# A change to a kernel

A Trainium2 kernel in raw Bass. Each change is traced through the code before it is run; then its result is given, and at the end why.

## The inputs

From the reference program:

~~~python
kernel_name = 'mk_xattn_ffn_d2_seqx_r4_4f4fe9'
~~~

The reference program's inputs, by name, type and shape:

~~~text
x: float32 [16, 256, 256]
ctx_1024: float32 [16, 256, 256]
L0_xattn_Wk: float32 [256, 256]
L0_xattn_Wv: float32 [256, 256]
L0_xattn_bv: float32 [256]
L0_xattn_Wq: float32 [256, 256]
L0_xattn_bq: float32 [256]
L0_xattn_Wo: float32 [256, 256]
L0_xattn_bo: float32 [256]
L0_ffn_ln_g: float32 [256]
L0_ffn_ln_b: float32 [256]
L0_ffn_wq: float32 [256, 256]
L0_ffn_wk: float32 [256, 256]
L0_ffn_wv: float32 [256, 256]
L0_ffn_wo: float32 [256, 256]
L0_ffn_gate_w: float32 [8, 256]
L0_ffn_w1: float32 [8, 256, 1024]
L0_ffn_b1: float32 [8, 1024]
L0_ffn_w2: float32 [8, 1024, 256]
L0_ffn_b2: float32 [8, 256]
L1_xattn_Wq: float32 [256, 256]
L1_xattn_bq: float32 [256]
L1_xattn_Wk: float32 [256, 256]
L1_xattn_bk: float32 [256]
L1_xattn_Wv: float32 [256, 256]
L1_xattn_bv: float32 [256]
L1_ffn_wq: float32 [256, 256]
L1_ffn_bq: float32 [256]
L1_ffn_wk: float32 [256, 256]
L1_ffn_bk: float32 [256]
L1_ffn_wv: float32 [256, 256]
L1_ffn_bv: float32 [256]
L1_ffn_wo: float32 [256, 256]
L1_ffn_bo: float32 [256]
L1_ffn_ln1_g: float32 [256]
L1_ffn_ln1_b: float32 [256]
L1_ffn_ln2_g: float32 [256]
L1_ffn_ln2_b: float32 [256]
L1_ffn_wr: float32 [256, 8]
L1_ffn_w1: float32 [8, 256, 1024]
L1_ffn_b1: float32 [8, 1024]
L1_ffn_w2: float32 [8, 1024, 256]
L1_ffn_b2: float32 [8, 256]
~~~

## The kernel

This version passes the check below. Parts that the changes do not touch are left out, as marked.

~~~python
from contextlib import ExitStack
from itertools import product as product_of
import concourse.bass as bass
from concourse import mybir
F32 = mybir.dt.float32
F32R = mybir.dt.float32r
I32 = mybir.dt.int32
ALU = mybir.AluOpType
ACT = mybir.ActivationFunctionType
AX = mybir.AxisListType.X
P = 128
EPS = 1e-5
SLOT = 32
# ... lines 14 to 16 left out
C_SEL, C_HALF, C_EPS, C_FIRST, C_BASE, C_TRI, C_IDENT, C_PAST, C_ID, C_ALL = 8, 12, 16, 20, 28, 36, 164, 292, 296, 328
ROW = 256 + 4
def now(eng, value):
    eng.compute_val(value)
    return value
def wait_first(eng, static, sem, value):
    value = now(eng, value)
    eng.wait_ge(*static)
    eng.wait_ge(sem, value)
class Events:
    def __init__(self, sem, names):
        self.sem, self.names, self.done = sem, names.split(), []
    def start(self, eng):
        eng.sem_inc(self.sem, 1)
# ... lines 31 to 34 left out
    def tick(self, name):
        assert self.names[len(self.done) % len(self.names)] == name, (self.names, self.done, name)
        self.done.append(name)
        return self.sem, 1
class Heads:
    def __init__(self, name, width, D, sem):
        self.width = width
        self.nh = SLOT // width
        self.slots = D // SLOT
# ... lines 44 to 53 left out
        self.rows = sem(f"{name}_rows")
# ... lines 55 to 107 left out
def layers(nc, a, out, scratch, sem, ident, ones, cst, logits, bank):
    B, S, D = a["x"].shape
    NE, _, FD = a["L0_ffn_w1"].shape
    DC, FC = D // P, FD // P
    assert S == 2 * P and DC == 2 and FC == 8 and B % NE == 0
    x_d = a["x"].rearrange("b (t p) d -> b p t d", p=P)
    ctx_d = a["ctx_1024"].rearrange("b (t p) d -> b p t d", p=P)
    res_d = out[0:B * S, :].rearrange("(b t p) d -> b p t d", p=P, t=2)
    tok_d = scratch["tokens"].rearrange("(b t p) d -> b p t d", p=P, t=2)
    w1_d = a["L0_ffn_w1"].rearrange("e (c p) f -> e p c f", p=P)
    w2_d = a["L0_ffn_w2"].rearrange("e (f p) d -> e p f d", p=P)
    with ExitStack() as stack:
        def sb(name, shape, dt=F32):
            return stack.enter_context(nc.sbuf_tensor(name, shape, dt))
        def tile(name, dt=F32):
            return sb(name, [P, 2, D], dt)
        MA, WA, MC, WvC = tile("MA"), tile("WA"), tile("MC"), tile("WvC")
        wB = {n: tile(f"wB_{n}") for n in ("wq", "wk", "wv", "wo")}
        wD = {n: tile(f"wD_{n}") for n in ("wq", "wk", "wv", "wo")}
        wr = sb("wr", [P, DC, NE])
        cols, b1T = sb("cols", [P, 24]), sb("b1T", [P, B, FC])
        rowA, rowbvC, rowu, rowbvD, rowboD, rowg2, rowb2 = (
            sb(n, [P, 1, D]) for n in ("rowA", "rowbvC", "rowu", "rowbvD", "rowboD", "rowg2", "rowb2"))
        qkbias = sb("qkbias", [P, 4])
        bqbk = sb("bqbk", [P, 1])
        X0, CX, XB, X1, X1c, Yc, X2, X3, XF, N, Y, YB = (
            tile(n) for n in ("X0", "CX", "XB", "X1", "X1c", "Yc", "X2", "X3", "XF", "N", "Y", "YB"))
        nT, cxT, qT, PR, pT, cT, AOT, XFT, H2, RES = (
            tile(n) for n in ("nT", "cxT", "qT", "PR", "pT", "cT", "AOT", "XFT", "H2", "RES"))
# ... lines 137 to 144 left out
        HT = sb("HT", [P, FC, 2 * P])
        KS = HT[:, :, :].rearrange("p (c g) t -> p c g t", c=DC)
        KSs = HT
        QS = {8: sb("QS0", [P, 8, D], F32R), 16: sb("QS1", [P, 8, D], F32R)}
        KM = {8: sb("KM0", [P, 8, 4, D], F32R), 16: sb("KM1", [P, 8, 2, D], F32R)}
        MX, MH, MT = sb("MX", [P, 2, 2, 4]), sb("MH", [P, 2, 2, 4], F32R), sb("MT", [P, 2, 2, P])
        PT = sb("PT", [P, 8, 2, D])
        VA = {w: sb(f"VA{w}", [P, 2, D // w * (w + 1) + SLOT - w - 1]) for w in (8, 16)}
        OS = sb("OS", [P, 8, D])
        rh = sb("rh", [P, 4, 4, 4])
        raw = {n: PT[:, i, :, :] for i, n in enumerate(("WqA", "WkA", "WvA", "WoA", "WqC", "WkC"))}
        vecs, b1rows = OS[0:24, 0, 0:P], OS[:, 1, 0:P]
        PART_RESTS = {"k": (False, False, True), "q": (False, True, False)}
        def stacked(width, w, part, g):
            stack_ = KS if w == "k" else QS[width][:, :, :].rearrange("p (c g) t -> p c g t", c=DC)
# ... lines 160 to 167 stand in the diff
            return bank[b][:, :].rearrange("p (c t) -> p c t", c=2)
        def row(t):
            return t[:, :, :].broadcast_to([P, 2, D])
        COLS = ["L0_xattn_bv", "L0_xattn_bq", "L0_ffn_ln_g", "L0_ffn_ln_b", "L1_xattn_bq", "L1_xattn_bk",
                "L1_ffn_bq", "L1_ffn_bk", "L1_ffn_ln1_g", "L1_ffn_ln1_b",
                "L1_ffn_ln2_g", "L1_ffn_ln2_b"]
        NV = 2 * len(COLS)
# ... lines 175 to 181 stand in the diff
        STACKED, RESTED = 16 * (PARTS - 1) * 4, 16 * 4
        h0, h1 = Heads("h0", 8, D, sem), Heads("h1", 16, D, sem)
        pe = {"A": Events(sem("pe_A"), "nT cxT qT s pT cT o"),
              "B1": Events(sem("pe_B1"), "nT k q v"), "HB": Events(sem("pe_HB"), "os0 os1 os2 os3"),
              "B2": Events(sem("pe_B2"), "aoT wo xfT f0 f1 f2 f3 y"),
              "C": Events(sem("pe_C"), "nT cxT qT self s pT cT o"),
              "D1": Events(sem("pe_D1"), "nT k q v"), "HD": Events(sem("pe_HD"), "os0 os1"),
              "D2": Events(sem("pe_D2"), "aoT wo nT lg")}
        dve = {"A": Events(sem("dve_A"), "bn mv uw n cxT max nb pT rs x"),
               "B1": Events(sem("dve_B1"), "bn mv uw y n kl ql v"), "HB": Events(sem("dve_HB"), "rh0 os0 rh1 os1 rh2 os2 rh3 os3"),
               "B2": Events(sem("dve_B2"), "aoT xf xfT x"),
               "C": Events(sem("dve_C"), "bn mv uw n cxT c0 c max mxs mxc nb z rs diag pT x"),
               "D1": Events(sem("dve_D1"), "bn mv uw y n kl ql v"), "HD": Events(sem("dve_HD"), "rh0 os0 rh1 os1"),
               "D2": Events(sem("dve_D2"), "aoT xp bn mv uw n h2T lg")}
        pool = {"A": Events(sem("pool_A"), "r xb"), "B1": Events(sem("pool_B1"), "r"), "HB": Events(sem("pool_HB"), "x1 y"),
                "B2": Events(sem("pool_B2"), "xb"), "C": Events(sem("pool_C"), "r xb prT"), "D1": Events(sem("pool_D1"), "r yb"),
                "D2": Events(sem("pool_D2"), "r g h2 res")}
        act = {"A": Events(sem("act_A"), "nT qT exp cT"), "B1": Events(sem("act_B1"), "zT kh qh mask0 mask1"),
               "B2": Events(sem("act_B2"), "f0 f1 f2 f3"), "C": Events(sem("act_C"), "nT qT exp pn cT"),
               "D1": Events(sem("act_D1"), "zT kh qh mask0 mask1")}
        def wait(eng, table, part, rnd, name):
            eng.wait_ge(table[part].sem, table[part].at(rnd, name))
# ... lines 204 to 219 stand in the diff
            def load_x(b):
                sp.dma_start(X0[:, :, :], x_d[b]).then_inc(s_x, 16)
            def load_cx(b, s):
                sp.dma_start(CX[:, :, :], ctx_d[b]).then_inc(s, 16)
            def load_w(b):
                e = now(sp, b % NE)
                sp.dma_start(W1[:, :, :], w1_d[e]).then_inc(s_w, 16)
                sp.dma_start(W2[:, :, :], w2_d[e]).then_inc(s_w, 16)
                sp.dma_start(B2[:, 0, :], a["L0_ffn_b2"][e].partition_broadcast(P)).then_inc(s_w, 16)
            def ready(table, part, rnd, name):
# ... lines 230 to 245 stand in the diff
                    now(sp, b)
                    ready(act, part, b, w + "h")
                    for part_, rest in enumerate(PART_RESTS[w]):
                        for g in range(4) if not rest else ():
                            dst, src = stacked(width, w, part_, g)
                            sp.dma_start(dst, src).then_inc(s_stack[s, w], 16)
                now(sp, b)
                ready(dve, part, b, "ql")
                for g in range(4):
                    dst, src = stacked(width, "q", PART_RESTS["q"].index(True), g)
                    sp.dma_start(dst, src).then_inc(s_rests[s, "q"], 16)
            def lin1(b):
                first = isinstance(b, int) and b == 0
                yield from idle(6)
                if not first:
                    ready(pe, "A", b, "cT")
                    load_cx(now(sp, b - 1), s_cxC)
# ... lines 263 to 270 left out
                stacks("B1", "B", 8, b)
                yield
                yield
            def lin2(b, more):
                yield from idle(6)
                if not (isinstance(b, int) and b == B - 1):
                    nb = now(sp, b + 1)
# ... lines 278 to 283 left out
                if more:
                    nb = now(sp, b + 2)
                    load_cx(nb, s_cxA)
                    load_x(nb)
                elif b == B - 2:
                    load_cx(B - 1, s_cxC)
                yield
                yield from idle(3)
                stacks("D1", "D", 16, b)
                yield
                yield
# ... lines 295 to 300 stand in the diff
                yield
# ... lines 302 to 334 stand in the diff
                yield
                yield from idle(5)
                power("B1", b)
                yield
                yield from idle(2)
                rests("B1", "B", 8, b)
                yield
                yield
            def heads_b(b):
                yield from idle(HEADS_B - 1)
                if not (isinstance(b, int) and b == 0):
# ... lines 346 to 350 left out
            def lin2(b, more):
# ... lines 352 to 354 left out
                g.tensor_tensor(XB[:, :, :], X1c[:, :, :], row(B2), ALU.add).then_inc(*pool["B2"].tick("xb"))
# ... lines 356 to 360 left out
                g.tensor_tensor(XB[:, :, :], X2[:, :, :], row(rowbvC), ALU.add).then_inc(*pool["C"].tick("xb"))
                yield
                yield
                ready(act["C"].sem, act["C"].at(b, "qT"))
                g.tensor_tensor(prT[:, :, :], qT[:, :, :], nT[:, :, :], ALU.mult).then_inc(*pool["C"].tick("prT"))
# ... lines 366 to 370 left out
                g.tensor_tensor(YB[:, :, :], YD[:, :, :], row(rowboD), ALU.add).then_inc(*pool["D1"].tick("yb"))
# ... lines 372 to 376 left out
            def post(b, last):
# ... lines 378 to 381 left out
                ready(dve["D2"].sem, dve["D2"].at(b, "n"))
                g.tensor_tensor(H2[:, :, :], N[:, :, :], row(rowg2), ALU.mult).then_inc(*pool["D2"].tick("g"))
                ready(pool["D2"].sem, pool["D2"].at(b, "g"))
                g.tensor_tensor(H2[:, :, :], H2[:, :, :], row(rowb2), ALU.add).then_inc(*pool["D2"].tick("h2"))
                g.tensor_tensor(RES[:, :, :], X3[:, :, :], XP[:, :, :], ALU.add).then_inc(*pool["D2"].tick("res"))
                yield
                yield from idle(2)
            schedule(g.Fori, B, lin1, lin2, post, heads_b, lambda b: idle(HEADS_D), lambda b: None, lambda b: None)
# ... lines 390 to 395 stand in the diff
                for c in range(2):
                    for r in range(2):
                        i = t.transpose(halves(b)[:, c, r * P:(r + 1) * P], src[:, r, c * P:(c + 1) * P], ident)
                return i
            def product(b, lhsT, rhs, m=2, last=True):
                for o in range(m):
                    for c in range(2):
                        i = mm(halves(b)[:, o, :], lhsT[:, c, o * P:(o + 1) * P], rhs[:, c, :], start=c == 0, stop=last and c == 1)
                return i
            t.transpose(bank[0][:, 0:NV], vecs, ident[0:NV, 0:NV])
            t.transpose(bank[1][:, 0:P], b1rows, ident).then_inc(s_setpe, 1)
            turn(2, raw["WoA"]).then_inc(s_setpe, 1)
            turn(3, raw["WqC"]).then_inc(s_setpe, 1)
            turn(4, raw["WkC"]).then_inc(s_setpe, 1)
            product(5, raw["WqA"], raw["WkA"]).then_inc(s_setpe, 1)
            t.wait_ge(s_set, 4)
            product(6, raw["WvA"], nT).then_inc(s_setpe, 1)
            product(7, qT, cxT).then_inc(s_setpe, 1)
            for o in range(2):
                for c in range(2):
                    mm(bank[0][:, NV + o:NV + 1 + o], raw["WkA"][:, c, o * P:(o + 1) * P], col("L0_xattn_bq", c), start=c == 0, stop=c == 1)
                for c in range(2):
                    i = mm(bank[0][:, NV + 2 + o:NV + 3 + o], cxT[:, c, o * P:(o + 1) * P], col("L1_xattn_bq", c), start=c == 0, stop=c == 1)
            i.then_inc(s_setpe, 1)
            for c in range(2):
                i = mm(bank[1][:, 0:1], col("L1_xattn_bq", c).broadcast_to([P, P]), col("L1_xattn_bk", c), start=c == 0, stop=c == 1)
            i.then_inc(s_setpe, 1)
            for c in range(2):
                i = mm(bank[2][:, 0:D], col("L0_xattn_bv", c).broadcast_to([P, P]), nT[:, c, :], start=c == 0, stop=c == 1)
            i.then_inc(s_setpe, 1)
            for c in range(2):
# ... lines 427 to 432 stand in the diff
                V, K, Q, per = VA[h.width], KM[h.width], QS[h.width], h.width + 1
                base = {n: now(t, b * v) for n, v in dict(scored=h.slots * h.units, head=h.heads, slot=h.slots, group=h.groups).items()}
                for i, p in product_of(range(h.slots + 3), range(h.pairs)):
                    if (i, p) == (0, 0):
                        wait(t, act, before, b, "mask0")
                        t.wait_ge(s_stack[s, "q"], b * STACKED + STACKED)
                        t.wait_ge(s_rests[s, "q"], b * RESTED + RESTED)
                    if (i, p) == (h.slots // 2, 0):
                        wait(t, act, before, b, "mask1")
                    if i < h.slots:
                        for u in range(2 * p, 2 * p + 2):
# ... lines 444 to 447 left out
                            mm(halves(n % 2), Q[0:MROW, i, r * P:(r + 1) * P], K[0:MROW, i, 2 * pair:2 * pair + 2, :], start=True, stop=True).then_inc(h.scored, 1)
                    if 1 <= i <= h.slots and p == 0:
                        t.wait_ge(h.parted, base["slot"] + i)
                        if i >= 2:
                            t.wait_ge(h.rows, base["slot"] + (i - 1))
# ... lines 453 to 455 left out
                    if 2 <= i <= h.slots + 1:
                        slot = i - 2
                        if p == 0:
                            t.wait_ge(h.rows, base["slot"] + (slot + 1))
                        for j in range(2 * p, 2 * p + 2):
# ... lines 461 to 463 left out
                            for kc in range(2):
                                x = mm(halves(2 + n % 2)[:, kc, :], K[:, slot, j, kc * P:(kc + 1) * P], Q[:, slot, :], start=True, stop=True)
# ... lines 466 to 490 left out
            def lin1(b):
                yield from idle(2)
                if isinstance(b, int) and b < 2:
# ... lines 494 to 499 left out
                turn(6, N).then_inc(*E.tick("nT"))
                t.wait_ge(s_cxA, b * 16 + 16)
                turn(7, CX).then_inc(*E.tick("cxT"))
                yield
                wait(t, act, "A", b, "nT")
                product(6, MA, nT).then_inc(*E.tick("qT"))
                yield
                wait(t, act, "A", b, "qT")
                wait(t, dve, "A", b, "cxT")
                product(7, qT, cxT).then_inc(*E.tick("s"))
# ... lines 510 to 517 left out
                product(6, cT, WA).then_inc(*E.tick("o"))
# ... lines 519 to 522 left out
                turn(7, N).then_inc(*E.tick("nT"))
                yield
                wait(t, act, "B1", b, "zT")
                product(7, wB["wk"], zT).then_inc(*E.tick("k"))
                product(6, wB["wq"], zT).then_inc(*E.tick("q"))
                yield
                wait(t, dve, "B1", b, "ql")
                product(6, zT, wB["wv"]).then_inc(*E.tick("v"))
                yield
            def lin2(b, more):
                E = pe["B2"]
                if isinstance(b, int) and b == 0:
                    wait(t, dve, "B1", 1, "v")
                elif final(b):
# ... lines 537 to 542 left out
                product(7, AOT, wB["wo"]).then_inc(*E.tick("wo"))
# ... lines 544 to 558 left out
                for r in range(2):
                    for f in range(FC):
                        x = mm(halves(7)[:, r, :], HT[:, f, r * P:(r + 1) * P], W2[:, f, :], start=f == 0, stop=f == FC - 1)
# ... lines 562 to 568 left out
                turn(6, N).then_inc(*E.tick("nT"))
                t.wait_ge(s_cxC, b * 16 + 16)
                turn(7, CX).then_inc(*E.tick("cxT"))
                yield
                wait(t, act, "C", b, "nT")
                product(6, MC, nT).then_inc(*E.tick("qT"))
                yield
                wait(t, pool, "C", b, "prT")
                wait(t, dve, "C", b, "cxT")
                for r in range(2):
                    for c in range(2):
                        x = mm(bank[7][:, r:r + 1], prT[:, c, r * P:(r + 1) * P], ones[:, 0:1], start=c == 0, stop=c == 1)
                x.then_inc(*E.tick("self"))
                product(6, qT, cxT).then_inc(*E.tick("s"))
# ... lines 583 to 587 left out
                for o in range(2):
                    for c in range(2):
                        mm(halves(6)[:, o, :], CX[:, c, o * P:(o + 1) * P], pT[:, c, :], start=c == 0, stop=False)
                    for r in range(2):
                        x = mm(halves(6)[:, o, r * P:(r + 1) * P], N[:, r, o * P:(o + 1) * P], diag[:, r, :], start=False, stop=r == 1)
# ... lines 593 to 595 left out
                product(7, cT, WvC).then_inc(*E.tick("o"))
# ... lines 597 to 600 left out
                turn(6, N).then_inc(*E.tick("nT"))
                yield
                wait(t, act, "D1", b, "zT")
                product(6, wD["wk"], zT).then_inc(*E.tick("k"))
                product(7, wD["wq"], zT).then_inc(*E.tick("q"))
                yield
                wait(t, dve, "D1", b, "ql")
                product(7, zT, wD["wv"]).then_inc(*E.tick("v"))
                yield
            def post(b, last):
# ... lines 611 to 613 left out
                elif last:
# ... lines 615 to 620 left out
                product(7, AOTD, wD["wo"]).then_inc(*E.tick("wo"))
                yield
                yield
                wait(t, dve, "D2", b, "n")
                turn(6, N).then_inc(*E.tick("nT"))
                yield
                wait(t, dve, "D2", b, "h2T")
                for r in range(2):
                    for c in range(2):
                        x = mm(bank[7][:, r * NE:(r + 1) * NE], H2T[:, c, r * P:(r + 1) * P], wr[:, c, :], start=c == 0, stop=c == 1)
                x.then_inc(*E.tick("lg"))
                yield
# ... lines 633 to 665 stand in the diff
                    x = v.bn_stats(bn[:, r, :], X[:, r, :])
                x.then_inc(*E.tick("bn"))
                wait_first(v, (s_cst, 2), E.sem, E.at(b, "bn"))
                for r in range(2):
                    x = v.bn_aggr(mv[:, r, :], bn[:, r, :])
                x.then_inc(*E.tick("mv"))
                wait(v, dve, part, b, "mv")
                v.tensor_scalar(uw[:, 0:2], mv[:, :, 1], EPS, None, ALU.add)
                v.tensor_scalar(uw[:, 2:4], mv[:, :, 1], 1.0 + EPS, EPS * EPS, ALU.mult, ALU.add).then_inc(*E.tick("uw"))
            def norm(dst, X, k):
                for r in range(2):
                    x = v.tensor_scalar(dst[:, r, :], X[:, r, :], mv[:, r, 0:1], rr[:, k + r:k + r + 1], ALU.subtract, ALU.mult)
                return x
            def take(part, bnk, dst, b, name):
                wait(v, pe, part, b, name)
                v.tensor_copy(dst[:, :, :], halves(bnk)).then_inc(*dve[part].tick(name))
            def rests(part, b, qbank, kbank, bias):
                for n, bnk, head, rest, name in (("k", kbank, KH, KL, "L1_ffn_bk"), ("q", qbank, QH, QL, "L1_ffn_bq")):
                    wait(v, act, part, b, n + "h")
                    if bias:
                        for c in range(2):
                            x = v.scalar_tensor_tensor(rest[:, c, :], halves(bnk)[:, c, :], col(name, c), head[:, c, :].bitcast(F32), ALU.add, ALU.subtract)
                    else:
                        x = v.tensor_tensor(rest, halves(bnk), head.bitcast(F32), ALU.subtract)
                    x.then_inc(*dve[part].tick(n + "l"))
            def values(part, b, w, bnk, bias):
                wait(v, pe, part, b, "v")
                for r in range(2):
                    dst = VA[w][:, r, 0:D // w * (w + 1)].rearrange("p (h d) -> p h d", d=w + 1)[:, :, 0:w]
                    src = halves(bnk)[:, r, :].rearrange("p (h d) -> p h d", d=w)
                    if bias:
                        x = v.tensor_tensor(dst, src, rowbvD[:, 0, :].rearrange("p (h d) -> p h d", d=w), ALU.add)
                    else:
                        x = v.tensor_copy(dst, src)
                x.then_inc(*dve[part].tick("v"))
            def heads(part, h, b):
                E, Q = dve[part], QS[h.width]
                base = {n: now(v, b * k) for n, k in dict(scored=h.slots * h.units, slot=h.slots).items()}
                for i, p in product_of(range(h.slots + 3), range(h.pairs)):
                    if i < h.slots:
                        for u in range(2 * p, 2 * p + 2):
# ... lines 707 to 709 left out
                            v.tensor_reduce(MX[:, i % 2, r, 2 * pair:2 * pair + 2], halves(n % 2), AX, ALU.max).then_inc(h.maxed, 1)
                    if 1 <= i <= h.slots and p == 0:
                        v.wait_ge(h.turned, base["slot"] + i)
                        v.tensor_copy(Q[MROW:P, i - 1, :], bank[5][MROW:P, 0:D]).then_inc(h.rows, 1)
                    if i < h.slots and p == h.pairs - 1:
# ... lines 715 to 724 left out
                for q in range(h.groups // 2):
# ... lines 726 to 729 left out
                    wait(v, dve, part, b, f"rh{q}")
                    v.tensor_tensor(AO[h.width][:, r, half * per:(half + 1) * per].rearrange("p (g j d) -> p g j d", g=4, j=4), ps[:, :, :, 0:h.width],
                                    rh[:, q, :, :].unsqueeze(3).broadcast_to([P, 4, 4, h.width]), ALU.mult).then_inc(*E.tick(f"os{q}"))
                    yield
            def lin1(b):
                E = dve["A"]
                v.wait_ge(s_x, b * 16 + 16)
                moments("A", X0, b)
# ... lines 738 to 744 stand in the diff
                wait(v, pe, "A", b, "s")
                v.tensor_reduce(st[:, 0:2], halves(7), AX, ALU.max).then_inc(*E.tick("max"))
                wait(v, dve, "A", b, "max")
                v.tensor_scalar(st[:, 2:4], st[:, 0:2], -float(D) ** -0.5, None, ALU.mult).then_inc(*E.tick("nb"))
                yield
                take("A", 6, pT, b, "pT")
                v.reciprocal(st[:, 6:8], st[:, 4:6]).then_inc(*E.tick("rs"))
                yield
# ... lines 753 to 757 left out
                for r in range(2):
                    x = v.scalar_tensor_tensor(X1[:, r, :], halves(6)[:, r, :], st[:, 6 + r:7 + r], XB[:, r, :], ALU.mult, ALU.add)
# ... lines 760 to 771 left out
                values("B1", b, 8, 6, False)
                yield
            def lin2(b, more):
# ... lines 775 to 780 left out
                v.tensor_tensor(XF[:, :, :], halves(7), Yc[:, :, :], ALU.add).then_inc(*E.tick("xf"))
# ... lines 782 to 787 left out
                v.tensor_tensor(X2[:, :, :], halves(7), XB[:, :, :], ALU.add).then_inc(*E.tick("x"))
# ... lines 789 to 795 left out
                take("C", 7, cxT, b, "cxT")
                yield
                wait(v, dve, "C", b, "n")
                for r in range(2):
                    x = v.tensor_tensor_reduce(out=PR[:, r, :], in0=N[:, r, :], in1=rowu[:, 0, :], scale=1.0, scalar=0.0,
                                               op0=ALU.mult, op1=ALU.add, accum_out=st[:, 10 + r:11 + r])
                x.then_inc(*E.tick("c0"))
                wait(v, dve, "C", b, "c0")
                v.tensor_scalar(st[:, 10:12], st[:, 10:12], bqbk[:, 0:1], None, ALU.add).then_inc(*E.tick("c"))
                yield
                wait(v, pe, "C", b, "s")
                v.tensor_reduce(st[:, 0:2], halves(6), AX, ALU.max).then_inc(*E.tick("max"))
# ... lines 808 to 810 left out
                v.tensor_tensor(st[:, 12:14], st[:, 12:14], st[:, 10:12], ALU.add).then_inc(*E.tick("mxc"))
# ... lines 812 to 815 left out
                v.tensor_tensor(st[:, 14:16], st[:, 4:6], st[:, 8:10], ALU.add).then_inc(*E.tick("z"))
# ... lines 817 to 828 left out
                for r in range(2):
                    x = v.scalar_tensor_tensor(X3[:, r, :], halves(7)[:, r, :], st[:, 6 + r:7 + r], XB[:, r, :], ALU.mult, ALU.add)
# ... lines 831 to 842 left out
                values("D1", b, 16, 7, True)
                yield
            def post(b, last):
# ... lines 846 to 850 left out
                v.tensor_tensor(XP[:, :, :], halves(7), YB[:, :, :], ALU.add).then_inc(*E.tick("xp"))
# ... lines 852 to 857 left out
                wait(v, pe, "D2", b, "nT")
                for c in range(2):
                    x = v.tensor_scalar(H2T[:, c, :], halves(6)[:, c, :], col("L1_ffn_ln2_g", c), col("L1_ffn_ln2_b", c), ALU.mult, ALU.add)
# ... lines 861 to 865 left out
            schedule(v.Fori, B, lin1, lin2, post, lambda b: heads("HB", h0, b), lambda b: heads("HD", h1, b), lambda b: None, lambda b: None)
        @block.scalar
        def _(s_):
            s_.wait_ge(s_set, NSET)
            for events in act.values():
                events.start(s_)
            def take(part, bnk, dst, b, name, tick=None):
                wait(s_, pe, part, b, name)
                s_.activation(dst[:, :, :], halves(bnk), ACT.Copy).then_inc(*act[part].tick(tick or name))
            def take_cols(part, bnk, dst, b, name, tick, scale=None, bias=None):
                wait(s_, pe, part, b, name)
                for c in range(2):
                    kw = {} if scale is None else {"scale": col(scale, c)}
                    x = s_.activation(dst[:, c, :], halves(bnk)[:, c, :], ACT.Identity, bias=bias(c), **kw)
                x.then_inc(*act[part].tick(tick))
            def masks(part, s, w, b):
                s_.wait_ge(s_stack[s, "k"], b * STACKED + STACKED)
                s_.wait_ge(s_rests[s, "k"], b * RESTED + RESTED)
                for half in range(2):
                    for j in range(SLOT // w):
                        x = s_.activation(KM[w][0:MROW, 4 * half:4 * half + 4, j, :], KSs[0:MROW, 4 * half:4 * half + 4, :], ACT.Copy,
                                          scale=cst[0:MROW, C_MASK[w] + j:C_MASK[w] + j + 1])
                    x.then_inc(*act[part].tick(f"mask{half}"))
            def heads(n_steps, h, b):
                base = {n: now(s_, b * k) for n, k in dict(head=h.heads, group=h.groups).items()}
# ... lines 891 to 893 left out
                for i, p in product_of(range(h.slots + 3), range(h.pairs)):
                    for j in range(2 * p, 2 * p + 2) if 2 <= i <= h.slots + 1 else ():
# ... lines 896 to 899 left out
                        s_.activation(PT[:, n % 8, :, :], halves(2 + n % 2), ACT.Exp, scale=h.scale).then_inc(h.exp, 1)
# ... lines 901 to 903 left out
                yield from idle(n_steps - (h.slots + 3) * h.pairs)
            def lin1(b):
                yield from idle(2)
                take("A", 6, nT, b, "nT")
                yield
                take_cols("A", 6, qT, b, "qT", "qT", bias=lambda c: qkbias[:, c:c + 1])
                yield
                wait(s_, dve, "A", b, "nb")
                for r in range(2):
                    x = s_.activation(PR[:, r, :], halves(7)[:, r, :], ACT.Exp, bias=st[:, 2 + r:3 + r], scale=float(D) ** -0.5, accum_out=st[:, 4 + r:5 + r])
# ... lines 914 to 919 left out
                take_cols("B1", 7, zT, b, "nT", "zT", "L0_ffn_ln_g", lambda c: col("L0_ffn_ln_b", c))
# ... lines 921 to 925 left out
            def lin2(b, more):
                yield from idle(3)
                for k in range(4):
                    for f in (2 * k, 2 * k + 1):
                        if f % 2 == 0:
                            wait_first(s_, (s_set, NSET), pe["B2"].sem, pe["B2"].at(b, f"f{k}"))
                        x = s_.activation(HT[:, f, :], halves(7 - k % 2)[:, f % 2, :], ACT.Gelu, bias=b1T[:, bass.ts(b, 1), f])
# ... lines 933 to 936 left out
                take("C", 6, nT, b, "nT")
                yield
                take_cols("C", 6, qT, b, "qT", "qT", bias=lambda c: qkbias[:, 2 + c:3 + c])
                yield
                wait(s_, dve, "C", b, "nb")
                for r in range(2):
                    x = s_.activation(PR[:, r, :], halves(6)[:, r, :], ACT.Exp, bias=st[:, 2 + r:3 + r], accum_out=st[:, 4 + r:5 + r])
# ... lines 944 to 952 left out
                take_cols("D1", 6, zT, b, "nT", "zT", "L1_ffn_ln1_g", lambda c: col("L1_ffn_ln1_b", c))
# ... lines 954 to 958 left out
            schedule(s_.Fori, B, lin1, lin2, lambda b, last: idle(POST), lambda b: heads(HEADS_B, h0, b), lambda b: heads(HEADS_D, h1, b),
                     lambda b: masks("B1", "B", 8, b), lambda b: masks("D1", "D", 16, b))
def experts(nc, a, out, scratch, sem, ident, ones, cst, logits, bank):
    B, S, D = a["x"].shape
    T = B * S
    NE, _, FD = a["L1_ffn_w1"].shape
    NT, DC, FC = T // P, D // P, FD // P
    CAP = -(-T // 4)
# ... lines 967 to 969 left out
    NH = CAP // HALF
    assert NH == 2
    w1_d = a["L1_ffn_w1"].rearrange("e (c p) f -> e p c f", p=P)
    w2_d = a["L1_ffn_w2"].rearrange("e (f p) d -> e p f d", p=P)
    tok_d = scratch["tokens"].rearrange("(n p) d -> n p d", p=P)
    slots_d = scratch["slots"].rearrange("(e h r p) d -> (e h) p r d", h=NH, r=HT4, p=P)
    with ExitStack() as stack:
        def sb(name, shape, dt=F32):
            return stack.enter_context(nc.sbuf_tensor(name, shape, dt))
# ... lines 979 to 985 left out
        pay = sb("pay", [P, NT, ROW - D])
        RING = 8
        tk = sb("tk", [P, RING, ROW])
# ... lines 989 to 993 left out
        b1rows, b1T = sb("b1rows2", [NE * FC, P]), sb("b1T2", [P, NE, FC])
        xg = [sb(f"xg{i}", [P, HT4, ROW]) for i in range(2)]
# ... lines 996 to 1000 left out
        rows_ = [sb(f"rows{i}", [P, HT4], I32) for i in range(2)]
# ... lines 1002 to 1016 left out
        def pieces(i):
            for W, parts in ((W1[i], W1S[i]), (W2[i], W2S[i])):
                n = W.shape[1] // 2
# ... lines 1020 to 1025 left out
        def _(sp):
            sp.dma_start(b1rows[:, :], a["L1_ffn_b1"].rearrange("e (f p) -> (e f) p", p=P)).then_inc(s_ld, 16)
            for e in range(NE):
                sp.dma_start(B2[:, e, :], a["L1_ffn_b2"][e].partition_broadcast(P)).then_inc(s_ld, 16)
# ... lines 1030 to 1037 left out
            for i in range(2):
                sp.dma_start(xg[i][:, :, :], slots_d[i]).then_inc(s_xg[i], 16)
# ... lines 1040 to 1042 left out
            with sp.Fori(0, NE // 2) as k:
                ahead = [now(sp, (k * 4 + j + 2) % (NE * NH)) for j in range(4)]
                turned = [now(sp, 1 + (k * 4 + (j + 1))) for j in range(4)]
                known = [now(sp, (k * 4 + (j + 1)) * 3) for j in range(4)]
                split = [now(sp, (k + 1) * PIECES), now(sp, (k + 2) * PIECES)]
                nxt = [now(sp, (k * 2 + 3 + i) % NE) for i in range(2)]
                for j in range(4):
                    sp.wait_ge(s_xt, turned[j])
                    sp.wait_ge(s_meta, known[j])
                    sp.dma_start(xg[j % 2][:, :, :], slots_d[ahead[j]]).then_inc(s_xg[j % 2], 16)
# ... lines 1053 to 1062 left out
        def _(g):
            g.dma_start(out[T:T + P, :], cst[:, 0:D]).then_inc(s_add, 16)
            g.wait_ge(s_routed, 1)
            for n in range(NT):
                g.wait_ge(s_tk[n % RING], 16 * (n // RING + 1))
                g.wait_ge(s_pay, n + 1)
                for put in (put1, put2):
                    g.indirect_dma_start(out=scratch["slots"], out_offset=bass.IndirectOffsetOnAxis(ap=put[:, n:n + 1], axis=0),
# ... lines 1071 to 1073 left out
            with g.Fori(0, NE // 2) as k:
                for j in range(4):
                    for r in range(HT4):
                        n = (k * 4 + j) * HT4 + r
                        before = now(g, n * 16 + 16)
# ... lines 1079 to 1082 left out
                        g.indirect_dma_start(out=out, out_offset=bass.IndirectOffsetOnAxis(ap=rows_[j % 2][:, r:r + 1], axis=0),
                                             in_=yo[j % 2][:, r, :], in_offset=None,
                                             bounds_check=T + P - 1, oob_is_err=True, compute_op=ALU.add).then_inc(s_add, 16)
        @block.tensor
        def _(t):
# ... lines 1088 to 1091 left out
            for i, m in enumerate((m1, m2)):
                t.wait_ge(s_ex, 1 + i)
                mm(bank[2 * i][:, 0:NT * NE], cst[:, C_TRI:C_TRI + P], flat(m), start=True, stop=True)
                mm(bank[2 * i + 1][:, 0:NT * NE], ones, flat(m), start=True, stop=True).then_inc(s_cum, 1)
# ... lines 1096 to 1105 left out
            with t.Fori(0, NE // 2) as k:
                for j in range(4):
# ... lines 1108 to 1113 left out
                    for f in range(FC):
# ... lines 1115 to 1117 left out
                        for n, (p, q) in enumerate(TERMS):
# ... lines 1119 to 1124 left out
                    for half in range(HT4 // 2):
                        for f in range(FC):
                            if half == 0:
                                t.wait_ge(s_hl, u * FC + (f + 5))
                            for r in (2 * half, 2 * half + 1):
                                for n, (p, q) in enumerate(TERMS):
# ... lines 1131 to 1135 left out
        def _(s_):
# ... lines 1137 to 1150 left out
            with s_.Fori(0, NE // 2) as k:
                for j in range(4):
                    u, e, other = k * 4 + j, k * 2 + j // 2, 1 - j // 2
                    piece = pieces(other)
                    for f in range(FC):
                        free = now(s_, u * FC + (f + 1))
                        wait_first(s_, (s_bt, 1), s_h, u * FC + (f + 1))
                        s_.wait_ge(s_hl, free)
                        s_.activation(hid[:, f % 4, :], bank[HB[f % 4]][:, :], ACT.Relu, bias=b1T[:, bass.ds(e, 1), f]).then_inc(s_hid, 1)
# ... lines 1160 to 1166 left out
        def _(v):
# ... lines 1168 to 1172 left out
            def each(x):
                return x[:, :].unsqueeze(2).broadcast_to([P, NT, NE])
            def const(c):
                return cst[:, c:c + NE].unsqueeze(1).broadcast_to([P, NT, NE])
# ... lines 1177 to 1180 left out
            def first_max(src, m, dst):
                link(tt(A(eq), A(src), each(m), ALU.is_equal))
                link(tt(A(key), A(eq), const(C_FIRST), ALU.mult))
                link(v.tensor_reduce(kx[:, :], A(key), AX, ALU.max))
                link(tt(A(dst), A(key), each(kx), ALU.is_equal))
# ... lines 1186 to 1188 left out
            link(v.scalar_tensor_tensor(A(l2), A(m1), -3.0e38, A(logits), ALU.mult, ALU.add))
# ... lines 1190 to 1193 left out
            link(v.tensor_reduce(zs[:, :], A(pr), AX, ALU.add))
# ... lines 1195 to 1197 left out
            v.tensor_copy(b1T[:, :, :].rearrange("p e f -> p (e f)"), bank[7][:, 0:NE * FC])
            def places(i, m, loc, first_total):
# ... lines 1200 to 1202 left out
                link(sc(A(loc), view(2 * i), -1.0, None, ALU.add))
                link(v.tensor_copy(A(run), A(tot)))
                src, dst, step = run, cum, 1
                while step < NT:
                    v.tensor_copy(dst[:, 0:step, :], src[:, 0:step, :])
                    link(tt(dst[:, step:NT, :], src[:, step:NT, :], src[:, 0:NT - step, :], ALU.add))
                    src, dst, step = dst, src, 2 * step
                link(tt(loc[:, 1:NT, :], loc[:, 1:NT, :], src[:, 0:NT - 1, :], ALU.add))
                if first_total is not None:
                    link(tt(A(loc), A(loc), first_total[:, :, :].broadcast_to([P, NT, NE]), ALU.add))
                return src
            def use(m, loc, t_, g_, f_, put):
                link(v.scalar_tensor_tensor(A(keep), A(loc), float(CAP), A(m), ALU.is_lt, ALU.mult))
                link(v.tensor_reduce(g_[:, :], A(keep), AX, ALU.add))
                link(tt(A(key), A(keep), A(pr), ALU.mult))
                link(v.tensor_reduce(t_[:, :], A(key), AX, ALU.add))
                link(sc(A(key), A(loc), float(CAP - 1), None, ALU.min))
                link(tt(A(key), A(key), const(C_BASE), ALU.add))
                link(tt(A(key), A(key), A(m), ALU.mult))
                link(v.tensor_reduce(f_[:, :], A(key), AX, ALU.add))
                link(sc(w[:, :], g_[:, :], -float(NE * CAP), float(NE * CAP), ALU.mult, ALU.add))
                link(tt(w[:, :], w[:, :], f_[:, :], ALU.add))
                link(v.tensor_copy(put[:, :], w[:, :]))
            src = places(0, m1, loc1, None)
            total1 = sb("total1", [P, 1, NE])
            link(v.tensor_copy(total1[:, :, :], src[:, NT - 1:NT, :]))
# ... lines 1229 to 1232 left out
            link(tt(den[:, :], t1[:, :], t2[:, :], ALU.add))
# ... lines 1234 to 1242 left out
            for n, piece in enumerate(pieces(0)):
                split(0, piece, n + 1)
            v.tensor_copy(pay[:, :, 0], cst[:, C_ID:C_ID + NT])
# ... lines 1246 to 1248 left out
            for n in range(NT):
                if n >= RING:
                    v.wait_ge(s_sc[n % RING], 32 * (n // RING))
                v.tensor_copy(tk[:, n % RING, D:ROW], pay[:, n, :]).then_inc(s_pay, 1)
# ... lines 1253 to 1260 left out
            with v.Fori(0, NE // 2) as k:
                for j in range(4):
# ... lines 1263 to 1265 left out
                    v.scalar_tensor_tensor(where[b][:, :], xg[b][:, :, D], 0.0, cst[:, C_PAST:C_PAST + HT4], ALU.is_equal, ALU.mult)
# ... lines 1267 to 1272 left out
                    v.tensor_tensor(gate[b][:, :], gate[b][:, :], xg[b][:, :, D + 3], ALU.add).then_inc(s_meta, 1)
# ... lines 1274 to 1282 left out
                    for r in range(HT4):
                        v.wait_ge(s_y, 1 + u * HT4 + (r + 1))
                        v.tensor_tensor(yo[b][:, r, :], bank[YB[r]][:, 0:D], B2[:, bass.ds(e, 1), :].squeeze(1), ALU.add).then_inc(s_yb, 1)
                        v.wait_ge(s_yb, 1 + u * HT4 + (r + 1))
                        v.tensor_scalar(yo[b][:, r, :], yo[b][:, r, :], gate[b][:, r:r + 1], None, ALU.mult).then_inc(s_yv, 1)
def program(nc, a, out):
    B, S, D = a["x"].shape
    T, NE = B * S, a["L1_ffn_w1"].shape[0]
    CAP = -(-T // 4)
    scratch = {n: nc.dram_tensor(f"{n}_dram", shape, F32, kind="Internal").ap()
               for n, shape in (("tokens", (T, D)), ("slots", (NE * CAP, ROW)))}
    with ExitStack() as stack:
        def sem(name):
            return stack.enter_context(nc.semaphore(name))
        cst_t = stack.enter_context(nc.sbuf_tensor("cst", [P, C_ALL], F32))
        ones_t = stack.enter_context(nc.sbuf_tensor("ones", [P, P], F32))
        logits = stack.enter_context(nc.sbuf_tensor("logits", [P, T // P, NE], F32))
        bank = [stack.enter_context(nc.psum_tensor(f"bank{i}", [P, 512], F32)) for i in range(8)]
        ident, ones = cst_t[:, C_IDENT:C_IDENT + P], ones_t[:, :]
        layers(nc, a, out, scratch, sem, ident, ones_t, cst_t, logits, bank)
        experts(nc, a, out, scratch, sem, ident, ones, cst_t, logits, bank)
_UNUSED = ("L0_ffn_gate_w",)
def constants(NE, CAP, T):
# ... lines 1306 to 1321 left out
def kernel(**inputs):
# ... lines 1323 to 1329 left out
    B, S, D = named["x"].shape
# ... lines 1331 to 1338 left out
~~~

## The check

Each version is built for the chip and then run in the instruction-level simulator with its race detector on. The run must end, and the outputs must be finite and agree with the reference within bounds. A version can fail by a data race, a semaphore race, a deadlock, NaN or inf, wrong values, a read of memory that it has not written, or a refusal by the build. The simulator fills memory that was never written with NaN and refuses most reads of bytes that still belong to an earlier tile. The race detector takes semaphore waits and drains, with what follows from them, as order. Queue order serves between TensorE's matmuls and transposes, except in the row-tile case below; on another engine it does not order a compute instruction's write after an earlier compute instruction's read, whatever the distance. It also counts as data races, when nothing orders them, two engines on one PSUM bank and 32-partition quadrant, reads included; two matmuls from different row tiles of one tiling mode into one bank and quadrant; and two Pool instructions in which different Q7 cores both read or both write the same 16 partitions, the cores being counted from each operand's start partition. A wait on an engine's compute instruction covers its earlier compute instructions. Most reads of SBUF or PSUM bytes last written under another tensor's name are refused, padding included.

## Change 1, to the kernel above

~~~diff
--- before.py
+++ after.py
@@ -160,8 +160,9 @@
             src = {"k": (KH, KL), "q": (QH, QL)}[w][PART_RESTS[w][part]]
             return (stack_[part * SLOT:(part + 1) * SLOT, :, g, :].bitcast(F32),
                     src[g * SLOT:(g + 1) * SLOT, :, :].bitcast(F32))
-        slots_d = scratch["slots"].rearrange("(n p r) d -> n p (r d)", p=P, r=4)
-        NZERO = 16 * slots_d.shape[0]
+        slots_d = scratch["slots"].rearrange("(n p r) d -> n p r d", p=P, r=4)
+        assert slots_d.shape[0] == B
+        zeros = sb("zeros", [P, 1, ROW])
         def final(b):
             return isinstance(b, int) and b == B - 1
         def halves(b):
@@ -175,7 +176,7 @@
         def col(name, c):
             i = 2 * COLS.index(name) + c
             return cols[:, i:i + 1]
-        s_load, s_zero, s_cst, s_setpe, s_set = (sem(n) for n in ("s_load", "s_zero", "s_cst", "s_setpe", "s_set"))
+        s_const, s_load, s_rest, s_zero, s_cst, s_setpe, s_set = (sem(n) for n in ("s_const", "s_load", "s_rest", "s_zero", "s_cst", "s_setpe", "s_set"))
         s_x, s_cxA, s_cxC, s_w, s_store = (sem(n) for n in ("s_x", "s_cxA", "s_cxC", "s_w", "s_store"))
         s_stack = {(s, w): sem(f"s_stack_{w}{s}") for s in "BD" for w in "kq"}
         s_rests = {(s, w): sem(f"s_rests_{w}{s}") for s in "BD" for w in "kq"}
@@ -204,16 +205,17 @@
         block = stack.enter_context(nc.Block())
         rows = lambda n: a[n].rearrange("(c p) d -> p c d", p=P)
         loads = [(raw[n], rows(f"L0_xattn_{n[:2]}" if n[2] == "A" else f"L1_xattn_{n[:2]}")) for n in raw]
-        loads += [(WvC[:, :, :], rows("L1_xattn_Wv"))]
-        loads += [(w[n][:, :, :], rows(f"{layer}_ffn_{n}")) for w, layer in ((wB, "L0"), (wD, "L1")) for n in w]
-        loads.append((wr[:, :, :], rows("L1_ffn_wr")))
         loads += [(vecs[2 * i:2 * i + 2, :], a[n].rearrange("(c p) -> c p", p=P)) for i, n in enumerate(COLS)]
         loads += [(b1rows[r * NE * FC:(r + 1) * NE * FC, :], a["L0_ffn_b1"].rearrange("e (f p) -> (e f) p", p=P)) for r in range(B // NE)]
-        loads += [(t[:, 0, :], a[n].partition_broadcast(P)) for t, n in (
-            (rowA, "L0_xattn_bo"), (rowbvC, "L1_xattn_bv"), (rowbvD, "L1_ffn_bv"), (rowboD, "L1_ffn_bo"),
+        loads.append((rowA[:, 0, :], a["L0_xattn_bo"].partition_broadcast(P)))
+        rest_loads = [(wB[n][:, :, :], rows(f"L0_ffn_{n}")) for n in wB]
+        rest_loads += [(WvC[:, :, :], rows("L1_xattn_Wv"))]
+        rest_loads += [(wD[n][:, :, :], rows(f"L1_ffn_{n}")) for n in wD]
+        rest_loads.append((wr[:, :, :], rows("L1_ffn_wr")))
+        rest_loads += [(t[:, 0, :], a[n].partition_broadcast(P)) for t, n in (
+            (rowbvC, "L1_xattn_bv"), (rowbvD, "L1_ffn_bv"), (rowboD, "L1_ffn_bo"),
             (rowg2, "L1_ffn_ln2_g"), (rowb2, "L1_ffn_ln2_b"))]
-        loads.append((cst[:, :], a["constants"]))
-        NLOAD = 16 * len(loads)
+        NLOAD, NREST = 16 * len(loads), 16 * len(rest_loads)
         NSET = 11
         @block.sync
         def _(sp):
@@ -230,16 +232,14 @@
                 value = now(sp, table[part].at(rnd, name))
                 sp.wait_ge(s_cst, 1)
                 sp.wait_ge(table[part].sem, value)
+            sp.dma_start(cst[:, :], a["constants"]).then_inc(s_const, 16)
             load_x(0)
             load_cx(0, s_cxA)
             for dst, src in loads:
                 sp.dma_start(dst, src).then_inc(s_load, 16)
+            for dst, src in rest_loads:
+                sp.dma_start(dst, src).then_inc(s_rest, 16)
             load_w(0)
-            sp.wait_ge(s_cst, 1)
-            zeros = HT[:, :, :].rearrange("p f t -> p (f t)")
-            for i in range(slots_d.shape[0]):
-                sp.dma_start(slots_d[i], zeros[:, 0:4 * ROW]).then_inc(s_zero, 16)
-            sp.wait_ge(s_zero, NZERO)
             sp.sem_inc(s_store, 16)
             def stacks(part, s, width, b):
                 for w in "kq":
@@ -295,6 +295,7 @@
             def post(b, last):
                 yield from idle(2)
                 ready(pool, "D2", b, "h2")
+                sp.dma_start(slots_d[now(sp, b)], zeros[:, :, :].broadcast_to([P, 4, ROW])).then_inc(s_zero, 16)
                 sp.dma_start(tok_d[now(sp, b)], H2[:, :, :]).then_inc(s_store, 16)
                 ready(pool, "D2", b, "res")
                 sp.dma_start(res_d[now(sp, b)], RES[:, :, :]).then_inc(s_store, 16)
@@ -302,33 +303,34 @@
                 yield from idle(2)
             schedule(sp.Fori, B, lin1, lin2, post, lambda b: idle(HEADS_B), lambda b: idle(HEADS_D), lambda b: None, lambda b: None)
             sp.wait_ge(s_store, 16 + B * 32)
+            sp.wait_ge(s_zero, B * 16)
         @block.gpsimd
         def _(g):
             def ready(sem_, value):
                 wait_first(g, (s_cst, 1), sem_, value)
-            g.memset(HT[:, :, :], 0.0).then_inc(s_cst, 1)
+            g.memset(zeros[:, :, :], 0.0).then_inc(s_cst, 1)
+            g.memset(ones[:, :], 1.0)
             g.memset(MT[:, :, :, :], 0.0)
             for w in VA:
-                g.memset(VA[w][:, :, :], 0.0)
-                g.memset(QS[w][:, :, :].bitcast(F32), 0.0)
-                g.memset(KM[w][:, :, :, :].bitcast(F32), 0.0)
-            g.memset(ones[:, :], 1.0).then_inc(s_cst, 1)
+                x = g.memset(VA[w][:, :, :], 0.0)
+            x.then_inc(s_cst, 1)
+            for events in pool.values():
+                events.start(g)
+            g.wait_ge(s_const, 16)
             def power(part, b):
                 ready(dve[part].sem, dve[part].at(b, "uw"))
                 g.tensor_tensor(rr[:, :], uw[:, :], cst[:, C_HALF:C_HALF + 4], ALU.pow).then_inc(*pool[part].tick("r"))
             def rests(part, s, width, b):
-                if isinstance(b, int) and b == 0 and s == "B":
-                    g.wait_ge(s_zero, NZERO)
                 ready(dve[part].sem, dve[part].at(b, "kl"))
                 for i in range(4):
                     dst, src = stacked(width, "k", PART_RESTS["k"].index(True), i)
                     g.dma_start(dst, src).then_inc(s_rests[s, "k"], 16)
-            g.wait_ge(s_load, NLOAD)
-            g.wait_ge(s_set, NSET)
-            for events in pool.values():
-                events.start(g)
             def lin1(b):
                 power("A", b)
+                if isinstance(b, int) and b == 0:
+                    g.wait_ge(s_load, NLOAD)
+                    g.wait_ge(s_rest, NREST)
+                    g.wait_ge(s_set, NSET)
                 yield
                 ready(dve["A"].sem, dve["A"].at(b, "n"))
                 g.tensor_tensor(XB[:, :, :], X0[:, :, :], row(rowA), ALU.add).then_inc(*pool["A"].tick("xb"))
@@ -390,6 +392,7 @@
         @block.tensor
         def _(t):
             mm = t.matmul
+            t.wait_ge(s_const, 16)
             t.wait_ge(s_load, NLOAD)
             t.wait_ge(s_cst, 2)
             def turn(b, src):
@@ -427,6 +430,7 @@
                 i = mm(bank[3][:, 0:D], col("L1_xattn_bk", c).broadcast_to([P, P]), qT[:, c, :], start=c == 0, stop=c == 1)
             i.then_inc(s_setpe, 1)
             t.wait_ge(s_set, NSET)
+            t.wait_ge(s_rest, NREST)
             for events in pe.values():
                 events.start(t)
             def heads(part, before, s, h, b):
@@ -633,33 +637,32 @@
             schedule(t.Fori, B, lin1, lin2, post, lambda b: heads("HB", "B1", "B", h0, b), lambda b: heads("HD", "D1", "D", h1, b), lambda b: None, lambda b: None)
         @block.vector
         def _(v):
-            v.wait_ge(s_load, NLOAD)
-            v.wait_ge(s_cst, 2)
-            for w in VA:
+            for events in dve.values():
+                events.start(v)
+            def setup():
+                v.wait_ge(s_setpe, 1)
+                v.tensor_copy(cols[:, :], bank[0][:, 0:NV])
+                v.tensor_copy(b1T[:, :, :].rearrange("p b f -> p (b f)"), bank[1][:, 0:P]).then_inc(s_set, 1)
+                for n, (dst, b) in enumerate(((nT, 2), (qT, 3), (cxT, 4))):
+                    v.wait_ge(s_setpe, 2 + n)
+                    v.tensor_copy(dst[:, :, :], halves(b)).then_inc(s_set, 1)
+                for n, (dst, b) in enumerate(((MA, 5), (WA, 6), (MC, 7))):
+                    v.wait_ge(s_setpe, 5 + n)
+                    v.tensor_copy(dst[:, :, :], halves(b)).then_inc(s_set, 1)
+                v.wait_ge(s_setpe, 8)
+                v.tensor_copy(qkbias[:, :], bank[0][:, NV:NV + 4]).then_inc(s_set, 1)
+                v.wait_ge(s_setpe, 9)
+                v.tensor_copy(bqbk[:, :], bank[1][:, 0:1]).then_inc(s_set, 1)
+                v.wait_ge(s_setpe, 10)
+                v.tensor_tensor(rowA[:, 0, :], bank[2][:, 0:D], rowA[:, 0, :], ALU.add).then_inc(s_set, 1)
+                v.wait_ge(s_setpe, 11)
+                v.tensor_copy(rowu[:, 0, :], bank[3][:, 0:D]).then_inc(s_set, 1)
+                v.wait_ge(s_set, NSET)
+            def picks(w):
                 v.memset(VA[w][:, :, 0:D // w * (w + 1)].rearrange("p k (h d) -> p k h d", d=w + 1)[:, :, :, w:w + 1], 1.0)
                 nh = SLOT // w
                 for slot in range(8):
                     v.tensor_copy(KM[w][MROW:P, slot, :, :], cst[MROW:P, C_SEL:C_SEL + nh].unsqueeze(2).broadcast_to([SLOT, nh, D]))
-            v.wait_ge(s_setpe, 1)
-            v.tensor_copy(cols[:, :], bank[0][:, 0:NV])
-            v.tensor_copy(b1T[:, :, :].rearrange("p b f -> p (b f)"), bank[1][:, 0:P]).then_inc(s_set, 1)
-            for n, (dst, b) in enumerate(((nT, 2), (qT, 3), (cxT, 4))):
-                v.wait_ge(s_setpe, 2 + n)
-                v.tensor_copy(dst[:, :, :], halves(b)).then_inc(s_set, 1)
-            for n, (dst, b) in enumerate(((MA, 5), (WA, 6), (MC, 7))):
-                v.wait_ge(s_setpe, 5 + n)
-                v.tensor_copy(dst[:, :, :], halves(b)).then_inc(s_set, 1)
-            v.wait_ge(s_setpe, 8)
-            v.tensor_copy(qkbias[:, :], bank[0][:, NV:NV + 4]).then_inc(s_set, 1)
-            v.wait_ge(s_setpe, 9)
-            v.tensor_copy(bqbk[:, :], bank[1][:, 0:1]).then_inc(s_set, 1)
-            v.wait_ge(s_setpe, 10)
-            v.tensor_tensor(rowA[:, 0, :], bank[2][:, 0:D], rowA[:, 0, :], ALU.add).then_inc(s_set, 1)
-            v.wait_ge(s_setpe, 11)
-            v.tensor_copy(rowu[:, 0, :], bank[3][:, 0:D]).then_inc(s_set, 1)
-            v.wait_ge(s_set, NSET)
-            for events in dve.values():
-                events.start(v)
             def moments(part, X, b):
                 E = dve[part]
                 for r in range(2):
@@ -738,7 +741,17 @@
                 yield
                 wait(v, pool, "A", b, "r")
                 norm(N, X0, 0).then_inc(*E.tick("n"))
-                yield
+                if isinstance(b, int) and b == 0:
+                    v.wait_ge(s_load, NLOAD)
+                    setup()
+                yield
+                if isinstance(b, int) and b == 0:
+                    v.wait_ge(s_const, 16)
+                    v.wait_ge(s_cst, 2)
+                    v.wait_ge(s_rest, NREST)
+                    picks(8)
+                elif isinstance(b, int) and b == 1:
+                    picks(16)
                 take("A", 7, cxT, b, "cxT")
                 yield
                 yield
~~~

### Trace

1. Hunks in order.
- `slots_d` keeps four dims; assert added; new SBUF tensor `zeros` [128,1,260].
- New semaphores `s_const`, `s_rest`.
- Load list split into `loads`, `rest_loads` and a separate `cst` DMA.
- sync: zero DMAs from `HT` and the `s_zero` wait go.
- `post` on sync: one zero DMA per trip; final wait `B * 16`.
- gpsimd: `HT`, `QS`, `KM` memsets go; pool events start early; the load, rest and set waits move into `lin1(0)` after `power`; `rests` loses its `s_zero` wait.
- tensor: waits on `s_const` and `s_rest`.
- vector: setup moves behind the first `norm`; `picks(8)` into `lin1(0)`, `picks(16)` into `lin1(1)`.

2. Shapes. `b1T` [P, B, FC] is filled from 128 columns with FC = 8, so B = 16. Constant columns 20 to 28 and 28 to 36 give NE = 8. T = 4096, CAP = 1024, slots 8192 rows, and 8192/512 = 16 = B. The assert holds. Trips b = 0, 7, 15 write rows 0-511, 3584-4095, 7680-8191: every slot row once.

3. Load counts. `loads` holds 6 raw, 12 vectors, 2 b1 blocks, 1 rowA: 21, NLOAD = 336. `rest_loads` holds 4 + 1 + 4 + 1 + 5 = 15, NREST = 240. With `cst` that is 37, the old list's 6+1+8+1+12+2+6+1. No load is lost. Each semaphore is awaited only at its full total.

4. Who reads `cst` first? Pool `power("A", 0)` reads C_HALF after `g.wait_ge(s_const, 16)`. PE reads `ident` after its own wait. Vector reads C_SEL in `picks`, after `v.wait_ge(s_const, 16)`. ScalarE reads C_MASK in `masks` after `s_set` NSET = 11, which vector reaches only through `s_setpe`, which PE raises after its `s_const` wait. All four are ordered.

5. Who reads the rest loads? PE waits NREST before its events. Pool waits it in `lin1(0)` before rowbvC or rowboD. Vector waits it before `picks(8)`, hence before rowbvD. rowA sits in `loads`: vector waits NLOAD before `setup()`, adds into it, and pool reads it after `g.wait_ge(s_set, NSET)`.

6. Is there a cycle at the start? Vector: start events, `s_x` 16, bn, wait `s_cst` 2, mv, uw, wait pool "r". Pool: memsets raise `s_cst` to 2, start events, `s_const`, wait uw, raise "r"; only then does it wait for `s_set`. Vector then does `norm`, waits NLOAD and enters `setup()`. PE needs const, load and cst, then trades `s_setpe` and `s_set` with vector. PE waits on no pool event before NSET. The chain ends: pool's "r" precedes pool's wait on `s_set`.

7. `s_cst` counting: `zeros` raises it to 1, the last `VA` memset to 2. Does 2 cover `ones`, `MT` and both `VA`? `x` is the last memset in the loop, issued after those, and a wait on an engine's compute instruction covers its earlier compute instructions. Before `picks` memsets a `VA` column, vector has waited `s_cst` 2, so that overwrite is ordered. Sync reads `zeros` after `ready`, which contains `sp.wait_ge(s_cst, 1)`.

8. Setup temporaries. `setup()` writes nT, qT, cxT while `N` already holds the normed X0; none of those is an operand of `norm`. PE's `turn(6, N)` comes after its NSET wait, when bank 6 has been copied (set count 6). ScalarE rewrites nT only after NSET and PE's "nT". Vector's `take("A", 7, cxT)` waits PE's "cxT", issued after PE's setup read of cxT. Bank 0 columns NV.. are written after `t.wait_ge(s_set, 4)`, past the first copy's count 1. The banks are ordered.

9. The removed memsets: does any read now meet NaN? `picks` broadcasts to [SLOT, nh, D] over MROW:P, so MROW = 96.
- KM rows 0-95: `masks` writes slots 0-3 then 4-7, every j (4 for w = 8, 2 for w = 16), all D columns. PE waits mask0, and mask1 at i = 4, before scoring.
- KM rows 96-127: `picks(w)` writes all 8 slots, all nh, all 256 columns. PE's full-height read `K[:, slot, j, ...]` follows `t.wait_ge(h.rows, ...)`, raised by a vector copy later in vector's stream than `picks`.
- QS rows 0-95: q parts 0 and 2 by `stacks`, part 1 by `stacks` too, on `s_rests`; 4 g by 2 c fill 8 slots. PE waits both totals: STACKED = 16·2·4 = 128, RESTED = 64.
- QS rows 96-127: `Q[MROW:P, i - 1, :]`, slot 0 at i = 1, slot 7 at i = 8; the full read of slot i - 2 waits rows slot + 1.
Every read row has a writer.

10. `HT` without its memset: `stacked` for "k" writes rows 0-95 of `KS`, and `masks` reads `KSs[0:MROW]` only after the k totals. Part 2 comes from Pool's DMA, parts 0 and 1 from sync. Rows 96-127 are first touched by the Gelu writes, which fill every f. The dropped pool wait on `s_zero` guarded only the old zero source; no DMA reads `HT` for zeros now.

11. Does `picks(16)` run? It needs `lin1` called with the int 1. The schedule is left out. PE's `lin1` tests `b < 2` for ints, and static `lin2(0)` waits `dve B1` of round 1 "v"; `lin2(0)` also needs `s_cxC` from `load_cx(b - 1, s_cxC)` in sync's `lin1(1)`. That places `lin1(1)` in a static prologue, before heads with h1. VA16's ones land before `values("D1")` too, in disjoint columns.

12. Yield counts in vector's `lin1`: one yield stood between `norm` and `take`; one stands there now. Interleaving is unchanged.

13. Zero DMA in `post`: the source is a zero-step SBUF broadcast, and the DMA page lets a source repeat; the destination names each element once, in DRAM. `s_zero` reaches 16·16 = 256 and sync waits that before leaving the block. Pool's scatter waits `s_tk`; the loads behind it are left out, but `tokens` itself depends on the same end-of-layers wait by sync, so they come after it. Scatter therefore follows the zeros.

14. Space: `zeros` adds 1040 bytes per partition. The printed tensors are large and lines 137 to 144 hide further tiles, so the total cannot be formed. This remains an open risk.

15. Early `events.start(v)`: each dve semaphore gets its one base increment from vector before any vector tick, and readers wait for values above it. No other increment can stand in for it.

16. Weighing: no fault was found. The riskiest new access is PE's full-height read of `KM` and `QS` without the zero fill; it is closed by `t.wait_ge(h.rows, base["slot"] + (slot + 1))`, with `picks` ahead on vector. What remains is unseen space and the unseen schedule. The forecast is a pass.

Verdict before the run: it passes the check (chance of passing: 83 in 100).

### Result

The version passed the check. It also gave the right result on a Trainium2 chip.

## Why change 1 passed

A near version failed with a data race:

~~~text
RaceCondition: Single-core race (core 0)
READ(cst) without proper synchronization with prior op WRITE(cst) that updates s_load to 16, but this READ only waited on s_load >= 0. The prior op is SDMA packets on HWDGE queue of SP (qSPDynamicHW) engines 0,1,2,3,4,5,6,7,8,9,10,11,12,13,14,15 (#2 on engine 0).
Prior Instruction I-54 :  SP DMACopy out=[dt.float32@cst_set:[[328, 128], [1, 328]]] in=[dt.float32@in_constants_dram_set:[[328, 128], [1, 328]]] queue=qSPDynamicHW mode=Copy oob_is_err=True cce_op=AluOpType.bypass single_packet=False ant_dge_precooked=True  update:S[s_load]+=16
[cut]
~~~

From that version to this one:

~~~diff
--- before.py
+++ after.py
@@ -177,5 +177,5 @@
             i = 2 * COLS.index(name) + c
             return cols[:, i:i + 1]
-        s_load, s_rest, s_zero, s_cst, s_setpe, s_set = (sem(n) for n in ("s_load", "s_rest", "s_zero", "s_cst", "s_setpe", "s_set"))
+        s_const, s_load, s_rest, s_zero, s_cst, s_setpe, s_set = (sem(n) for n in ("s_const", "s_load", "s_rest", "s_zero", "s_cst", "s_setpe", "s_set"))
         s_x, s_cxA, s_cxC, s_w, s_store = (sem(n) for n in ("s_x", "s_cxA", "s_cxC", "s_w", "s_store"))
         s_stack = {(s, w): sem(f"s_stack_{w}{s}") for s in "BD" for w in "kq"}
@@ -205,6 +205,5 @@
         block = stack.enter_context(nc.Block())
         rows = lambda n: a[n].rearrange("(c p) d -> p c d", p=P)
-        loads = [(cst[:, :], a["constants"])]
-        loads += [(raw[n], rows(f"L0_xattn_{n[:2]}" if n[2] == "A" else f"L1_xattn_{n[:2]}")) for n in raw]
+        loads = [(raw[n], rows(f"L0_xattn_{n[:2]}" if n[2] == "A" else f"L1_xattn_{n[:2]}")) for n in raw]
         loads += [(vecs[2 * i:2 * i + 2, :], a[n].rearrange("(c p) -> c p", p=P)) for i, n in enumerate(COLS)]
         loads += [(b1rows[r * NE * FC:(r + 1) * NE * FC, :], a["L0_ffn_b1"].rearrange("e (f p) -> (e f) p", p=P)) for r in range(B // NE)]
@@ -234,4 +233,5 @@
                 sp.wait_ge(s_cst, 1)
                 sp.wait_ge(table[part].sem, value)
+            sp.dma_start(cst[:, :], a["constants"]).then_inc(s_const, 16)
             load_x(0)
             load_cx(0, s_cxA)
@@ -317,4 +317,5 @@
             for events in pool.values():
                 events.start(g)
+            g.wait_ge(s_const, 16)
             def power(part, b):
                 ready(dve[part].sem, dve[part].at(b, "uw"))
@@ -392,4 +393,5 @@
         def _(t):
             mm = t.matmul
+            t.wait_ge(s_const, 16)
             t.wait_ge(s_load, NLOAD)
             t.wait_ge(s_cst, 2)
@@ -745,4 +747,5 @@
                 yield
                 if isinstance(b, int) and b == 0:
+                    v.wait_ge(s_const, 16)
                     v.wait_ge(s_cst, 2)
                     v.wait_ge(s_rest, NREST)
~~~

The easiest place to break was Pool's first use of `cst`. This version starts pool events early and moves `g.wait_ge(s_load, NLOAD)` behind `power("A", b)`. But `power` reads `cst[:, C_HALF:C_HALF + 4]`, and its own `ready` waits only on `s_cst` and vector's "uw", neither of which counts the `cst` DMA. What orders that read directly is `g.wait_ge(s_const, 16)`, matched by `sp.dma_start(cst[:, :], a["constants"]).then_inc(s_const, 16)`.

The near version shows what such a wait prevents where `cst` is loaded after `load_x(0)`. There `cst` was the first entry of `loads` on `s_load`, and Pool had no wait ahead of `power`. The message gives a `READ(cst)` that "only waited on s_load >= 0" after SP's copy into `cst`. The reader's name is cut; it is likely Pool's `power`, since PE and vector wait for `NLOAD` before they read `cst`, and ScalarE reads it behind `s_set`, which needs PE.

The deciding rule is the check's: semaphore waits give order. The Trainium skill's DMA page agrees that only the full increment means the data has landed. A semaphore of its own lets Pool wait for that single DMA at 16; an intermediate count on the shared `s_load` would not show which bytes had arrived. PE and vector gained the same wait because `NLOAD` no longer counts `cst`.

The trace in hindsight. The forecast was right. Step 4 decided it: it asks who reads `cst` first and closes Pool's `power("A", 0)` with `g.wait_ge(s_const, 16)`. Step 16 ranked the unfilled `KM` and `QS` rows as riskier, while the near run failed on `cst`.

The counts 336, 240, 37, 128, 64, 256 and 1040 hold on recount.

Step 11 infers the order of `lin1(1)` from a schedule left out, step 13 places the scatter by left-out loads, step 15 relies on the left-out `at`, and step 9 on the left-out `PARTS`. The pass settles the open doubt of step 14, since the build fitted, and shows that no fault was met in the others; the right result on a chip is a separate finding.

To carry over. When a start-up wait is moved later to let an engine begin early, list every buffer that the engine reads before the new place of the wait, constants included, and check that each loaded one has, ahead of that read, a wait on its own load's full count or on something that is ordered after that count.
